# A change to a kernel

A Trainium2 kernel in raw Bass. Each change is traced through the code before it is run; then its result is given, and at the end why.

## The inputs

From the reference program:

~~~python
kernel_name = 'mk_sandwich_d1_jaxref_r4_e679bc'
_drawn_inputs = setup_inputs
def setup_inputs(seed: int=0):
    np.random.seed(seed)
    _w = jnp.asarray
    def _L0_attn_setup():
        import jax, jax.numpy as jnp
        import numpy as np
        HIDDEN = 512
        N_HEADS = 16
        HEAD_DIM = HIDDEN // N_HEADS
        BATCH = 2
        SEQ = 512
        key = jax.random.key(seed)
        ks = jax.random.split(key, 9)
        std = HIDDEN ** (-0.5)
        inp = {'hidden_states': jax.random.normal(ks[0], (BATCH, SEQ, HIDDEN), dtype=jnp.float32), 'q_w': jax.random.normal(ks[1], (HIDDEN, HIDDEN), dtype=jnp.float32) * std, 'k_w': jax.random.normal(ks[2], (HIDDEN, HIDDEN), dtype=jnp.float32) * std, 'v_w': jax.random.normal(ks[3], (HIDDEN, HIDDEN), dtype=jnp.float32) * std, 'o_w': jax.random.normal(ks[4], (HIDDEN, HIDDEN), dtype=jnp.float32) * std, 'q_b': jnp.zeros((HIDDEN,), dtype=jnp.float32), 'k_b': jnp.zeros((HIDDEN,), dtype=jnp.float32), 'v_b': jnp.zeros((HIDDEN,), dtype=jnp.float32), 'o_b': jnp.zeros((HIDDEN,), dtype=jnp.float32)}
        return inp
    _L0_attn_in = _L0_attn_setup()
    def _L0_ffn_setup():
        import jax, jax.numpy as jnp
        import numpy as np
        HIDDEN = 512
        INTER = 2048
        BATCH, LOCAL_SEQ = (2, 1024)
        key = jax.random.key(seed)
        k1, k2, k3 = jax.random.split(key, 3)
        h_shard = jax.random.normal(k1, (BATCH, LOCAL_SEQ, HIDDEN), dtype=jnp.float32)
        w_gate_up = jax.random.normal(k2, (2 * INTER, HIDDEN), dtype=jnp.float32) * 0.02
        w_down = jax.random.normal(k3, (HIDDEN, INTER), dtype=jnp.float32) * 0.02
        return {'h_shard': h_shard, 'w_gate_up': w_gate_up, 'w_down': w_down}
    _L0_ffn_in = _L0_ffn_setup()
    _d = {'L0_attn_hidden_states': _L0_attn_in['hidden_states'], 'L0_attn_q_w': _L0_attn_in['q_w'], 'L0_attn_k_w': _L0_attn_in['k_w'], 'L0_attn_v_w': _L0_attn_in['v_w'], 'L0_attn_o_w': _L0_attn_in['o_w'], 'L0_attn_q_b': _L0_attn_in['q_b'], 'L0_attn_k_b': _L0_attn_in['k_b'], 'L0_attn_v_b': _L0_attn_in['v_b'], 'L0_attn_o_b': _L0_attn_in['o_b'], 'L0_ffn_w_gate_up': _L0_ffn_in['w_gate_up'], 'L0_ffn_w_down': _L0_ffn_in['w_down']}
    _x0 = _d['L0_attn_hidden_states']
    _d['L0_attn_hidden_states'] = jax.random.normal(jax.random.fold_in(jax.random.key(seed), 1), (2, 1024, 512), dtype=_x0.dtype)
    del _x0
    return _d
def setup_inputs(seed=0):
    import zlib
    import numpy as np
    out = dict(_drawn_inputs(seed))
    spreads = {'L0_attn_q_b': (0.0, 0.1),
     'L0_attn_k_b': (0.0, 0.1),
     'L0_attn_v_b': (0.0, 0.1),
     'L0_attn_o_b': (0.0, 0.1)}
    factors = {}
    for name, (base, spread) in spreads.items():
        noise = np.random.default_rng([zlib.crc32(name.encode()), seed]).standard_normal(out[name].shape)
        drawn = base * np.exp(spread * noise) if base else spread * noise
        out[name] = jnp.asarray(drawn.astype(out[name].dtype))
    for name, factor in factors.items():
        out[name] = (out[name] * factor).astype(out[name].dtype)
    return out
~~~

## The kernel

This version passes the check below. Parts that the changes do not touch are left out, as marked.

~~~python
import concourse.bass as bass
from concourse import mybir
from contextlib import ExitStack
import numpy as np
F32 = mybir.dt.float32
F32R = mybir.dt.float32r
BF16 = mybir.dt.bfloat16
ALU = mybir.AluOpType
ACT = mybir.ActivationFunctionType
P = 128
BATCH, SEQ, HID = 2, 1024, 512
HEADS, HD = 16, 32
INTER = 2048
KT = HID // P
TT = SEQ // P
CH = 512
NCH = SEQ // CH
UNITS = HEADS // 2
QK_ROWS = 3 * HD
ROWS = QK_ROWS + 2
SCALE = float(1.0 / np.sqrt(np.float32(HD)))
MASKED = -1.0e30
EPS = 1e-5
RING = 4
X_SLOTS = 5
DMA = 16
CHUNKS = INTER // P
BLK = 512
BLOCKS = BATCH * SEQ // BLK
BT = BLK // P
GU = 2 * P
SETS = 2
HALF = P * TT // SETS
SET = ((0, 3, 4, 7), (1, 2, 5, 6))
FOUR = (slice(0, 4, 3), slice(1, 3))
ROUNDS = [
    [(0, 0, 4)],
    [(1, 1, 3), (3, 3, 1)],
    [(2, 2, 2), (6, 6, 2)],
    [(0, 4, 4)],
    [(1, 4, 4)],
    [(2, 4, 4)],
    [(3, 4, 4)],
    [(4, 4, 4)],
    [(5, 5, 3), (7, 7, 1)],
]
NR = len(ROUNDS)
assert all(sum(n for _, _, n in pieces) * P == CH for pieces in ROUNDS)
assert sum(n for pieces in ROUNDS for _, _, n in pieces) == TT * (TT + 1) // 2
DIAGONALS = [sum(kt == t for kt, t, _ in pieces) for pieces in ROUNDS]
FIRST = (0, 3)
LAST_OF_Q0, LAST_OF_K0 = 2, 6
EARLY_VALUES, LATE_VALUES = (0, 1, 3, 2, 4), (5, 6, 7, 8)
RINGED = [r for r in range(NR) if r not in FIRST]
P_SLOTS = 4
ADDED_AFTER = {0: 1, 1: 3, 3: 4, 4: 4, 2: 5, 5: 6, 6: 7, 7: 8, 8: 10}
NADD = 10
MAXES = [(0, 2, 1), (0, 3, 1), (1, 3, 1), (1, 2, 1), (1, 1, 1), (0, 0, 1), (0, 1, 1), (1, 0, 1),
         (1, 4, 2), (0, 5, 2), (1, 5, 2), (1, 6, 2), (0, 4, 2), (0, 6, 2), (0, 7, 2), (1, 7, 2)]
assert sorted(m[:2] for m in MAXES) == [(h, t) for h in range(2) for t in range(TT)]
M_STEP = 48
MAX_OFF = [sum(m[2] for m in MAXES[:n]) for n in range(len(MAXES))]
BANKS_MAX = sum(m[2] for m in MAXES)
NEEDS_REST = TT
EARLY = 6
SPLIT_K = 2
STACK_DMAS = 6
ALL_UNITS = BATCH * UNITS
LAG_X = 2
AHEAD_X = 6
PROJECT_AFTER = {TT - 1: ((0, 0),), TT: ((0, 1),), 2 * TT - 3: ((1, 0),)}
START, _v = [], 0
for _t in range(2 * TT):
    START.append(("X", _t))
    for _p in PROJECT_AFTER.get(_t, ()):
        START.append(("P", _p))
        START += [("pad", _p)] * _p[0]
    if _t >= AHEAD_X - 1 and _t not in PROJECT_AFTER and _v < TT:
        START.append(("V", _v))
        _v += 1
assert _v == TT
FIRST_BANKS = MAX_OFF[EARLY]
SUM_BANKS = 2
V_STEPS = (-1, -1, 0, 2, 4, 6, 8, 9)
LAG_T = (3, 3)
FIRST_CHUNKS = (("O", 3), ("T", 5))
MID = [("V", t) for t, _s in enumerate(V_STEPS) if _s < 0]
END = []
for _seq, _lag in ((MID, LAG_T[0]), (END, LAG_T[1])):
    for _t in range(TT + _lag):
        if _t < TT:
            _seq.append(("O", _t))
        if _t >= _lag:
            _seq.append(("T", _t - _lag))
        if _seq is MID and _t in V_STEPS:
            _seq.append(("V", V_STEPS.index(_t)))
BEFORE_SUMS = V_STEPS.count(-1)
def has_sums(g):
    return g >= 0 and g % UNITS > 0
def use_body(g):
    use = len(START)
    for before in range(-1, g):
        use += (NCH if before >= 0 else 0) + (BANKS_MAX if before + 1 < ALL_UNITS else 0) + SUM_BANKS * has_sums(before)
        if before >= 0 and before % UNITS == UNITS - 1:
            use += SUM_BANKS + len(MID)
    return use
def use_of_max(g, n):
    return use_body(g - 1) + (NCH if g else 0) + MAX_OFF[n] + (SUM_BANKS * has_sums(g - 1) if n >= EARLY else 0)
def use_of_rows(g):
    return use_body(g)
def use_of_sums(g):
    if g % UNITS < UNITS - 1:
        return use_body(g + 1) + NCH + (FIRST_BANKS if g + 2 < ALL_UNITS else 0)
    if g + 1 < ALL_UNITS:
        return USE_MID + BEFORE_SUMS
    return use_body(g) + NCH + SUM_BANKS
USE_MID = use_body(UNITS) - SUM_BANKS - len(MID)
USE_END = use_of_sums(ALL_UNITS - 1) + 2
USES = USE_END + len(END)
assert use_body(0) % 2 == 0
def late_of(g, c):
    return 1 if g == 1 else 2 + NCH * (g - 2) + c
def use_of_p(g, c):
    return START.index(("P", (g, c)))
def use_of_xt(e):
    return START.index(("X", e))
def use_of(kind, b, t):
    if kind == "V" and b == 0:
        return START.index(("V", t))
    if kind == "V" or b == 0:
        n = MID.index((kind, t))
        return USE_MID + n + SUM_BANKS * (n >= BEFORE_SUMS)
    return USE_END + END.index((kind, t))
def scored(g, r, h):
    return 2 * (NR * g + r) + h + 1
def ring_slot(g, r):
    return (len(RINGED) * g + RINGED.index(r)) % P_SLOTS
def ring_before(g, r):
    n = len(RINGED) * g + RINGED.index(r) - P_SLOTS
    return (n // len(RINGED), RINGED[n % len(RINGED)]) if n >= 0 else None
def used(g, r):
    return 2 * g + (1 if r in EARLY_VALUES else 2)
def added(g, r):
    return NADD * g + ADDED_AFTER[r]
NORMS = 3 * BATCH * TT
ROOTS = 2 * TT + BATCH * (TT + 1)
def at(const, per, i):
    return const if i is None else i * per + const
def build(nc, x, qk_w, v_w, o_w, v_b, o_b, gu_w, dn_w, x1_dram, out):
    ctx = ExitStack()
    with ctx:
        def sb(stack, name, shape, dt=F32):
            return stack.enter_context(nc.sbuf_tensor(name, shape, dt))
        def sem(name):
            return ctx.enter_context(nc.semaphore(name))
        lead = sb(ctx, "lead", [P, 96])
        xt_hi = sb(ctx, "xt_hi", [P, BATCH, KT, SEQ], F32R)
        xt_lo = sb(ctx, "xt_lo", [P, BATCH, KT, SEQ], F32R)
        x_in = sb(ctx, "x_in", [P, X_SLOTS, HID])
        start = ExitStack()
        with start:
            vo_raw = sb(start, "vo_raw", [P, 2, KT, HID])
        att = ExitStack()
        with att:
            q_stack = sb(att, "q_stack", [P, 2, 2, SEQ], F32R)
            k_stack = sb(att, "k_stack", [P, 2, 2, SEQ], F32R)
            st_hi = sb(att, "st_hi", [P, NCH, CH], F32R)
            st_lo = sb(att, "st_lo", [P, NCH, CH], F32R)
            qk_raw = sb(att, "qk_raw", [P, KT * P])
            qk_hi = sb(att, "qk_hi", [P, 2, KT, P], F32R)
            qk_lo = sb(att, "qk_lo", [P, 2, KT, P], F32R)
            vw_hi = sb(att, "vw_hi", [P, KT, HID], F32R)
            vw_lo = sb(att, "vw_lo", [P, KT, HID], F32R)
            v = sb(att, "v", [P, TT, HID])
            attn = sb(att, "attn", [P, KT, SEQ])
            outs = sb(att, "outs", [P, HALF])
            v_bias = sb(att, "v_bias", [P, HID])
            ow_hi = sb(att, "ow_hi", [P, KT, HID], F32R)
            ow_lo = sb(att, "ow_lo", [P, KT, HID], F32R)
            firsts = sb(att, "firsts", [P, 2, 2, CH])
            p_sum = sb(att, "p_sum", [P, 2, SEQ])
            p_own = sb(att, "p_own", [P, 2, 2, CH])
            ident = sb(att, "ident", [P, P])
            ident_bf = sb(att, "ident_bf", [P, P], BF16)
            mask_q = sb(att, "mask_q", [P, SEQ], BF16)
            mask_k = sb(att, "mask_k", [P, 2, P], BF16)
            ones = sb(att, "ones", [P, HD])
            eps = sb(att, "eps", [P, 1])
            unused = sb(att, "unused", [P, 1])
            stats = sb(att, "stats", [P, BT, 6])
            mv = sb(att, "mv", [P, BT, 2])
            std = sb(att, "std", [P, BT])
            rstd = sb(att, "rstd", [P, BT])
            shift = sb(att, "shift", [P, BT])
            m_full = sb(att, "m_full", [P, TT, 2])
            inverse = sb(att, "inverse", [P, HALF // HD])
            qk_bias = sb(att, "qk_bias", [P, UNITS])
        p_ring = (x_in[:, 0:2], x_in[:, 2:4], p_own[:, 0], p_own[:, 1])
        o_bias = p_own[:, 0, 0]
        m_spread = x_in[:, 4, 0:TT * M_STEP].rearrange("p (t n) -> p t n", n=M_STEP)
        y, x1 = firsts[:, 0], firsts[:, 1]
        xn = p_sum.rearrange("p h (a n) -> p (h a) n", n=CH)[:, 0:2]
        ffn = ExitStack()
        with ffn:
            gu_raw = sb(ffn, "gu_raw", [P, 2, KT * GU])
            gu_hi = sb(ffn, "gu_hi", [P, 2, KT * GU], F32R)
            gu_lo = sb(ffn, "gu_lo", [P, 2, KT * GU], F32R)
            dn_raw = sb(ffn, "dn_raw", [P, 2, HID])
            dn_hi = sb(ffn, "dn_hi", [P, 2, HID], F32R)
            dn_lo = sb(ffn, "dn_lo", [P, 2, HID], F32R)
            silu = sb(ffn, "silu", [P, 2, BLK])
            h32 = sb(ffn, "h32", [P, 2, BLK])
            h_hi = sb(ffn, "h_hi", [P, 2, BLK], F32R)
            h_lo = sb(ffn, "h_lo", [P, 2, BLK], F32R)
            acc = sb(ffn, "acc", [P, BT, HID])
        ps = ctx.enter_context(nc.psum_tensor("ps", [P, 8, CH], F32))
        ps_cols = ps.rearrange("p b c -> p (b c)")
        ST_BANK, ACC_BANK, LATE_BANK = RING, RING + 2, RING + 3
        G_BANK, U_BANK = 4, 6
        consts_loaded = sem("consts_loaded")
        consts_made = sem("consts_made")
        x_loaded = [sem(f"x_loaded{s}") for s in range(X_SLOTS)]
        xn_ready = sem("xn_ready")
        y_ready = sem("y_ready")
        x1_ready = sem("x1_ready")
        x1_stored = [sem(f"x1_stored{s}") for s in range(2)]
        vo_loaded = [sem("vw_loaded"), sem("ow_loaded")]
        vo_hi_done = sem("vo_hi_done")
        vo_split = sem("vo_split")
        qk_loaded = sem("qk_loaded")
        qk_bias_loaded = sem("qk_bias_loaded")
        o_bias_loaded = sem("o_bias_loaded")
        qk_split = sem("qk_split")
        pool_hi = sem("pool_hi")
        bank_full = sem("bank_full")
        bank_free = sem("bank_free")
        late_full = sem("late_full")
        late_free = sem("late_free")
        xt_hi_ready = sem("xt_hi_ready")
        st_hi_ready = sem("st_hi_ready")
        q_loaded = [[sem(f"q_loaded{s}{c}") for c in range(NCH)] for s in range(2)]
        k_loaded = [[sem(f"k_loaded{s}{c}") for c in range(NCH)] for s in range(2)]
        m_ready = sem("m_ready")
        m_rows0 = sem("m_rows0")
        score_full = sem("score_full")
        p_ready = sem("p_ready")
        p_used = sem("p_used")
        p_added = sem("p_added")
        acc_read = sem("acc_read")
        half_normalised = sem("half_normalised")
        attn_split = sem("attn_split")
        attn_hi_ready = sem("attn_hi_ready")
        attn_last_split = sem("attn_last_split")
        var_ready = sem("var_ready")
        std_ready = sem("std_ready")
        dve = sem("dve")
        dve_unit = sem("dve_unit")
        qk_hi_done = sem("qk_hi_done")
        gu_hi_done = sem("gu_hi_done")
        dn_hi_done = sem("dn_hi_done")
        gu_loaded = [sem(f"gu_loaded{s}") for s in range(2)]
        dn_loaded = [sem(f"dn_loaded{s}") for s in range(2)]
        gu_split = sem("gu_split")
        dn_split = sem("dn_split")
        gu_full = sem("gu_full")
        silu_ready = sem("silu_ready")
        h_part = sem("h_part")
        h_ready = sem("h_ready")
        down_done = sem("down_done")
        out_full = sem("out_full")
        acc_out = sem("acc_out")
        rstd_ready = sem("rstd_ready")
        tile_normed = sem("tile_normed")
        out_ready = sem("out_ready")
        last_ready = sem("last_ready")
        out_stored = [sem(f"out_stored{s}") for s in range(2)]
        block = ctx.enter_context(nc.Block())
        @block.sync
        def _(sp):
            sp.dma_start(v_bias[:, :], v_b.partition_broadcast(P)).then_inc(consts_loaded, DMA)
            def load_x(n):
                before = n - X_SLOTS
                if before >= 4 * TT:
                    sp.wait_ge(out_ready, before - 4 * TT + 1)
                elif before >= 2 * TT:
                    sp.wait_ge(x1_ready, before - 2 * TT + 1)
                elif before >= 0:
                    sp.wait_ge(xn_ready, before + 1)
                e = n % (2 * TT)
                src = x1_dram if n >= 4 * TT else x
                sp.dma_start(x_in[:, n % X_SLOTS, :], src[e * P:(e + 1) * P, :]).then_inc(x_loaded[n % X_SLOTS], DMA)
            def load_qk(g):
                if g:
                    sp.wait_ge(qk_split, g)
                sp.dma_start(qk_raw[:, :], qk_w[g % UNITS][:, 0:KT * P]).then_inc(qk_loaded, DMA)
            def load_q(g, c):
                s = g % 2
                cols = slice(c * CH, (c + 1) * CH)
                for h in range(2):
                    for n, src in enumerate((st_hi, st_lo, st_hi)):
                        sp.dma_start(q_stack[n * HD:(n + 1) * HD, s, h, cols].bitcast(F32),
                                     src[h * HD:(h + 1) * HD, c, :].bitcast(F32)).then_inc(q_loaded[s][c], DMA)
            def load_k(g, c):
                s = g % 2
                cols = slice(c * CH, (c + 1) * CH)
                for h in range(2):
                    for n, src in enumerate((st_hi, st_hi, st_lo)):
                        sp.dma_start(k_stack[n * HD:(n + 1) * HD, s, h, cols].bitcast(F32),
                                     src[(2 + h) * HD:(3 + h) * HD, c, :].bitcast(F32)).then_inc(k_loaded[s][c], DMA)
# ... lines 310 to 322 left out
            def residual(b, extra):
                sp.wait_ge(p_used, 2 * UNITS * (b + 1))
                sp.wait_ge(p_added, NADD * UNITS * (b + 1))
                sp.dma_start(o_bias, o_b.partition_broadcast(P)).then_inc(o_bias_loaded, DMA)
                for t in range(X_SLOTS):
                    load_x((2 + b) * TT + t)
                for t in range(TT):
                    e = b * TT + t
                    sp.wait_ge(x1_ready, e + 1)
                    sp.dma_start(x1_dram[e * P:(e + 1) * P, :], x1[:, e % 2, :]).then_inc(x1_stored[e % 2], DMA)
                    if t + X_SLOTS < TT:
                        load_x((2 + b) * TT + t + X_SLOTS)
                    extra(t)
# ... lines 336 to 369 left out
            def of_turn(w, c, i):
                return w[c] if i is None else w[bass.ds(i * 2 + c, 1)].rearrange("a p n -> (a p) n")
            def load_gu(n, c, i=None):
                if n >= 2:
                    sp.wait_ge(gu_split, at(n - 1, 2, i))
                sp.dma_start(gu_raw[:, n % 2], of_turn(gu_w, c, i)).then_inc(gu_loaded[n % 2], DMA)
            def load_dn(n, c, i=None):
                if n >= 2:
                    sp.wait_ge(dn_split, at(n - 1, 2, i))
                sp.dma_start(dn_raw[:, n % 2], of_turn(dn_w, c, i)).then_inc(dn_loaded[n % 2], DMA)
# ... lines 380 to 382 left out
            def first_weights(t):
                for n in range(2):
                    if t == 2:
                        load_dn(n, n)
                    elif t == 5:
                        load_gu(2 + n, 2 + n)
# ... lines 389 to 391 left out
            def load_tiles(blk):
                for t in range(BT):
                    load_x(2 * BATCH * TT + blk * BT + t)
            def store(blk, t):
                e = blk * BT + t
                sp.dma_start(out[e * P:(e + 1) * P, :], acc[:, t, :]).then_inc(out_stored[e % 2], DMA)
# ... lines 398 to 442 left out
            def split(hi, lo, raw, done):
                nc.gpsimd.tensor_copy(hi, raw).then_inc(pool_hi, 1)
                made[0] += 1
                pool.wait_ge(pool_hi, made[0])
                nc.gpsimd.tensor_tensor(lo, raw, hi.bitcast(F32), ALU.subtract).then_inc(done, 1)
            def qk_rest(g):
                pool.wait_ge(qk_hi_done, g + 1)
                nc.gpsimd.tensor_tensor(qk_lo[:, g % 2], qk_raw[:, :], qk_hi[:, g % 2].bitcast(F32), ALU.subtract).then_inc(qk_split, 1)
            def add_up(g):
                def slot(r):
                    return p_ring[ring_slot(g, r)]
# ... lines 454 to 475 left out
            def split_attn(b, k):
                pool.wait_ge(bank_free, use_of_sums(b * UNITS + 2 * k + 1) + 2)
                split(xt_hi[:, b, k, :], xt_lo[:, b, k, :], attn[:, k, :], attn_split)
            def gu_rest(n, i=None):
                s = n % 2
                pool.wait_ge(gu_hi_done, at(n + 1, 2, i))
                nc.gpsimd.tensor_tensor(gu_lo[:, s], gu_raw[:, s], gu_hi[:, s].bitcast(F32), ALU.subtract).then_inc(gu_split, 1)
            def dn_rest(n, i=None):
                s = n % 2
                pool.wait_ge(dn_hi_done, at(n + 1, 2, i))
                nc.gpsimd.tensor_tensor(dn_lo[:, s], dn_raw[:, s], dn_hi[:, s].bitcast(F32), ALU.subtract).then_inc(dn_split, 1)
# ... lines 487 to 518 left out
            def add_x1(blk, t):
                e = blk * BT + t
                ex = 2 * BATCH * TT + e
                pool.wait_ge(tile_normed, blk * BT + t + 1)
                pool.wait_ge(x_loaded[ex % X_SLOTS], DMA * (ex // X_SLOTS + 1))
                nc.gpsimd.tensor_tensor(acc[:, t, :], x_in[:, ex % X_SLOTS, :], acc[:, t, :], ALU.add).then_inc(out_ready, 1)
            def weights_rest(n, i=None):
                gu_rest(n + 2, i)
                dn_rest(n + 1, i)
# ... lines 528 to 544 left out
            def root(norms, slot, tiles=1):
                act.wait_ge(var_ready, norms)
                nc.scalar.activation(std[:, slot:slot + tiles], mv[:, slot:slot + tiles, 1], ACT.Sqrt, bias=eps[:, :]).then_inc(std_ready, 1)
            def hi_of_xt(b, t, use):
                act.wait_ge(bank_full, use + 1)
                nc.scalar.activation(xt_hi[:, b, :, t * P:(t + 1) * P], ps[:, use % RING].rearrange("p (k c) -> p k c", k=KT),
                                     ACT.Copy).then_inc(xt_hi_ready, 1)
            def hi_of_proj(g, c, use=None):
                if use is None:
                    act.wait_ge(late_full, late_of(g, c))
                else:
                    act.wait_ge(bank_full, use + 1)
                bank = LATE_BANK if use is None else use % RING
                if g == 0 and c == 0:
                    act.wait_ge(qk_bias_loaded, DMA)
                if g >= 1:
                    act.wait_ge(q_loaded[(g - 1) % 2][c], DMA * STACK_DMAS * ((g - 1) // 2 + 1))
                    act.wait_ge(k_loaded[(g - 1) % 2][c], DMA * STACK_DMAS * ((g - 1) // 2 + 1))
                nc.scalar.activation(st_hi[:, c, :], ps[:, bank], ACT.Identity, bias=qk_bias[:, g % UNITS:g % UNITS + 1]).then_inc(st_hi_ready, 1)
            def hi_of_vo(n, hi):
                act.wait_ge(vo_loaded[n], DMA)
                nc.scalar.activation(hi[:, :, :], vo_raw[:, n], ACT.Copy).then_inc(vo_hi_done, 1)
            def hi_of_qk(g):
                s = g % 2
                act.wait_ge(qk_loaded, DMA * (g + 1))
                if g == 2:
                    act.wait_ge(bank_full, use_of_p(0, 1) + 1)
                elif g >= 3:
                    act.wait_ge(late_full, late_of(g - 2, 1))
                nc.scalar.activation(qk_hi[:, s].rearrange("p k n -> p (k n)"), qk_raw[:, :], ACT.Copy).then_inc(qk_hi_done, 1)
# ... lines 575 to 589 left out
            def copy_acc(g):
                act.wait_ge(p_used, 2 * (g + 1))
                if g:
                    act.wait_ge(bank_free, use_of_sums(g - 1) + SUM_BANKS)
                nc.scalar.activation(outs[:, :], ps[:, ACC_BANK], ACT.Copy).then_inc(acc_read, 1)
            def hi_of_attn(b, c):
                g = (b + 1) * UNITS - 1
                act.wait_ge(late_full, late_of(g, 1))
                if c == 0:
                    act.wait_ge(half_normalised, b + 1)
                else:
                    act.wait_ge(bank_free, use_of_sums(g) + 2)
                cols = slice(c * CH, (c + 1) * CH)
                nc.scalar.activation(xt_hi[:, b, KT - 1, cols], attn[:, KT - 1, cols], ACT.Copy).then_inc(attn_hi_ready, 1)
            def max_rows(g):
                use = use_of_rows(g)
                act.wait_ge(bank_full, use + NCH)
                first = use % RING * CH
                nc.scalar.activation(q_stack[QK_ROWS:ROWS, g % 2, 0], ps_cols[0:2, first:first + SEQ], ACT.Copy).then_inc(m_rows0, 1)
# ... lines 609 to 623 left out
            def residual(b, extra):
                lag = LAG_T[b]
                for t in range(TT + lag):
                    if t >= lag:
                        hi_of_xt(b, t - lag, use_of("T", b, t - lag))
                    if t <= TT:
                        slots = range(0 if t < TT else 1, 2 if t else 1)
                        root((2 + 2 * b) * TT + min(2 * t + 1, 2 * TT), slots[0], len(slots))
                    extra(t)
# ... lines 633 to 636 left out
                    root(e + 1, e % 2)
                if e >= LAG_X:
                    d = e - LAG_X
                    hi_of_xt(d // TT, d % TT, use_of_xt(d))
                    for g, c in PROJECT_AFTER.get(d, ()):
                        hi_of_proj(g, c, use_of_p(g, c))
                if e == 3:
                    hi_of_vo(0, vw_hi)
                elif e == 4:
                    hi_of_qk(0)
                elif e == 6:
                    hi_of_vo(1, ow_hi)
                elif e == 7:
                    hi_of_qk(1)
            hi_of_qk(2)
            hi_of_proj(1, 1)
            def hi_of_gu(n, i=None):
                s = n % 2
                act.wait_ge(gu_loaded[s], at(DMA * (n // 2 + 1), DMA, i))
                if n >= 2:
                    act.wait_ge(gu_full, at(2 * n - 2, 4, i))
                nc.scalar.activation(gu_hi[:, s], gu_raw[:, s], ACT.Copy).then_inc(gu_hi_done, 1)
            def hi_of_dn(n, i=None):
                s = n % 2
                act.wait_ge(dn_loaded[s], at(DMA * (n // 2 + 1), DMA, i))
                if n >= 2:
                    act.wait_ge(down_done, at(n - 1, 2, i))
                nc.scalar.activation(dn_hi[:, s], dn_raw[:, s], ACT.Copy).then_inc(dn_hi_done, 1)
            def silus(n, i=None):
                s = n % 2
                act.wait_ge(gu_full, at(2 * n + 1, 4, i))
                if n >= 2:
                    act.wait_ge(h_ready, at(n - 1, 2, i))
                nc.scalar.activation(silu[:, s, :], ps[:, G_BANK + s], ACT.Silu).then_inc(silu_ready, 1)
            def first_chunks(t):
                if t == 2:
                    hi_of_gu(1)
                elif t == 5:
                    hi_of_dn(0)
                elif TT <= t < TT + 2:
                    silus(t - TT)
            for b in range(BATCH):
                g0 = b * UNITS
                for s in range(2) if b else ():
                    act.wait_ge(x1_stored[s], DMA * b * TT // 2)
                nc.scalar.activation(unused[:, :], eps[:, :], ACT.Exp)
                for u in range(UNITS):
                    body(g0 + u)
                for c in range(NCH):
                    hi_of_attn(b, c)
                if b + 1 == BATCH:
                    hi_of_gu(0)
                residual(b, first_chunks if b + 1 == BATCH else lambda t: None)
            def chunk(n, i=None):
                if n >= 2:
                    silus(n, i)
                if n < BLOCKS * CHUNKS - 2:
                    hi_of_gu(n + 2, i)
                if n < BLOCKS * CHUNKS - 1:
                    hi_of_dn(n + 1, i)
            def norm(blk, t, src, dst=acc):
                nc.scalar.activation(dst[:, t, :], src[:, t, :], ACT.Identity, bias=shift[:, t:t + 1], scale=rstd[:, t:t + 1]).then_inc(tile_normed, 1)
            for blk in range(BLOCKS):
                n0 = blk * CHUNKS
                chunk(n0)
                chunk(n0 + 1)
                if blk:
                    root(NORMS + BT * blk, 0, BT)
                chunk(n0 + 2)
                if blk:
                    act.wait_ge(rstd_ready, blk)
                    norm(blk - 1, 0, acc)
                    norm(blk - 1, 1, acc)
                chunk(n0 + 3)
                if blk:
                    norm(blk - 1, 2, acc)
                    norm(blk - 1, 3, acc)
                with act.Fori(0, CHUNKS // 2 - 3) as i:
                    chunk(n0 + 4, i)
                    chunk(n0 + 5, i)
                chunk(n0 + CHUNKS - 2)
                chunk(n0 + CHUNKS - 1)
            done = NORMS + BT * (BLOCKS - 1)
            for t in range(BT):
                root(done + t + 1, t)
                if t:
                    act.wait_ge(rstd_ready, BLOCKS - 1 + t)
                    norm(BLOCKS - 1, t - 1, ps, ps if t == BT - 1 else acc)
        @block.vector
        def _(vec):
            n_dve = [0]
            def step(ins):
                n_dve[0] += 1
                ins.then_inc(dve, 1)
                vec.wait_ge(dve, n_dve[0])
            def moments(src, slot):
                step(nc.vector.bn_stats(stats[:, slot, :], src))
                nc.vector.bn_aggr(mv[:, slot, :], stats[:, slot, :]).then_inc(var_ready, 1)
            def centred(dst, src, slot):
                return nc.vector.tensor_scalar(dst, src, mv[:, slot, 0:1], rstd[:, slot:slot + 1], ALU.subtract, ALU.mult)
            def normed(dst, src, n, slot):
                vec.wait_ge(std_ready, n + 1)
                step(nc.vector.reciprocal(rstd[:, slot:slot + 1], std[:, slot:slot + 1]))
                return centred(dst, src, slot)
            tiles_lo = [0]
            def lo_of_xt(b, t, use):
                tiles_lo[0] += 1
                vec.wait_ge(xt_hi_ready, tiles_lo[0])
                cols = slice(t * P, (t + 1) * P)
                nc.vector.tensor_tensor(xt_lo[:, b, :, cols], ps[:, use % RING].rearrange("p (k c) -> p k c", k=KT),
                                        xt_hi[:, b, :, cols].bitcast(F32), ALU.subtract).then_inc(bank_free, 1)
            def lo_of_proj(g, c, use=None, banks=1):
                vec.wait_ge(st_hi_ready, NCH * g + c + 1)
                bank, free = (LATE_BANK, late_free) if use is None else (use % RING, bank_free)
                nc.vector.scalar_tensor_tensor(st_lo[:, c, :], ps[:, bank], qk_bias[:, g % UNITS:g % UNITS + 1], st_hi[:, c, :].bitcast(F32),
                                               ALU.add, ALU.subtract).then_inc(free, banks)
            def values(b, t):
                use = use_of("V", b, t)
                vec.wait_ge(bank_full, use + 1)
                if b and t == 0:
                    vec.wait_ge(p_used, 2 * UNITS * b)
                nc.vector.tensor_tensor(v[:, t, :], ps[:, use % RING], v_bias[:, :], ALU.add).then_inc(bank_free, 1)
            def maxima(g, tiles):
                for n in tiles:
                    h, t, banks = MAXES[n]
                    first = use_of_max(g, n)
                    vec.wait_ge(bank_full, first + banks)
                    scores = ps_cols[:, first % RING * CH:first % RING * CH + (t + 1) * P]
                    nc.vector.tensor_tensor_reduce(out=scores, in0=scores, in1=mask_q[:, SEQ - (t + 1) * P:], scale=1.0, scalar=MASKED,
                                                   op0=ALU.add, op1=ALU.max, accum_out=m_full[:, t, h:h + 1]).then_inc(bank_free, banks)
            def negated(g):
                use = use_of_rows(g)
                vec.wait_ge(bank_free, use)
                negative = ps[:, use % RING, 0:2 * TT].rearrange("p (t h) -> p t h", h=2)
                m_hi, m_lo = m_spread[:, :, 0:HD + 1:HD].bitcast(F32R), m_spread[:, :, 1:HD + 2:HD].bitcast(F32R)
                nc.vector.tensor_scalar(negative.bitcast(F32R), m_full[:, :, :], -1.0, None, ALU.mult).then_inc(dve_unit, 1)
                vec.wait_ge(dve_unit, g + 1)
                nc.vector.tensor_copy(m_hi, negative).then_inc(m_ready, 1)
                nc.vector.scalar_tensor_tensor(m_lo, m_full[:, :, :], -1.0, negative, ALU.mult, ALU.subtract).then_inc(m_ready, 1)
            def max_rows(g):
                use = use_of_rows(g)
                vec.wait_ge(bank_full, use + NCH)
                first = use % RING * CH
                nc.vector.tensor_copy(q_stack[QK_ROWS:ROWS, g % 2, 1], ps_cols[HD:HD + 2, first:first + SEQ]).then_inc(bank_free, NCH)
            def normalise(g, c):
                use, w = use_of_sums(g), HALF // NCH
                cols = slice(c * w, (c + 1) * w) if c is not None else slice(0, HALF)
                fours = slice(c, c + 1) if c is not None else slice(0, NCH)
                vec.wait_ge(bank_full, use + SUM_BANKS)
                vec.wait_ge(acc_read, g + 1)
                sums = ps[:, use % RING, cols]
                columns = ps[:, (use + 1) % RING, cols]
                vec.wait_ge(bank_free, use)
                blocks = w // HD if c is not None else HALF // HD
                step(nc.vector.transpose(columns, sums))
                step(nc.vector.reciprocal(inverse[:, 0:blocks], columns.rearrange("p (b r) -> p b r", r=HD)[:, :, 0]))
                step(nc.vector.transpose(sums, inverse[:, 0:blocks].unsqueeze(2).broadcast_to([P, blocks, HD])))
                to = attn[(g % 2) * 2 * HD:(g % 2 + 1) * 2 * HD, g % UNITS // 2].rearrange("p (a f n) -> p a f n", f=4, n=P)
                for half in range(SETS):
                    part = slice(half * 2 * HD, (half + 1) * 2 * HD)
                    done = nc.vector.tensor_tensor(to[:, fours, FOUR[half]], outs[part, cols].rearrange("p (a f n) -> p a f n", f=2, n=P),
                                                   ps[part, use % RING, cols].rearrange("p (a f n) -> p a f n", f=2, n=P), ALU.mult)
                if c == 0:
                    done.then_inc(half_normalised, 1)
                else:
                    done.then_inc(bank_free, SUM_BANKS)
            def lo_of_attn(b, c):
                vec.wait_ge(attn_hi_ready, NCH * b + c + 1)
                cols = slice(c * CH, (c + 1) * CH)
                nc.vector.tensor_tensor(xt_lo[:, b, KT - 1, cols], attn[:, KT - 1, cols], xt_hi[:, b, KT - 1, cols].bitcast(F32),
                                        ALU.subtract).then_inc(attn_last_split, 1)
            def body(g):
                ahead, projected = g + 1 < ALL_UNITS, g + 2 < ALL_UNITS
                negated(g)
                max_rows(g)
                if ahead:
                    maxima(g + 1, range(EARLY))
                if projected:
                    lo_of_proj(g + 2, 0)
                if has_sums(g):
                    normalise(g - 1, None)
                if ahead:
                    maxima(g + 1, range(EARLY, len(MAXES) - 4))
                if projected:
                    lo_of_proj(g + 2, 1)
                if ahead:
                    maxima(g + 1, range(len(MAXES) - 4, len(MAXES)))
            def hidden(n, i=None):
                s = n % 2
                vec.wait_ge(silu_ready, at(n + 1, 2, i))
                vec.wait_ge(gu_full, at(2 * n + 2, 4, i))
                nc.vector.tensor_tensor(h32[:, s, :], ps[:, U_BANK + s], silu[:, s, :], ALU.mult).then_inc(h_part, 1)
                vec.wait_ge(h_part, at(2 * n + 1, 4, i))
                if n >= 2:
                    vec.wait_ge(down_done, at(n - 1, 2, i))
                nc.vector.tensor_copy(h_hi[:, s, :], h32[:, s, :]).then_inc(h_part, 1)
                vec.wait_ge(h_part, at(2 * n + 2, 4, i))
                nc.vector.tensor_tensor(h_lo[:, s, :], h32[:, s, :], h_hi[:, s, :].bitcast(F32), ALU.subtract).then_inc(h_ready, 1)
            def residual(b):
                lag = LAG_T[b]
                for t in range(TT + lag):
                    e, e1 = b * TT + t, b * TT + t - 1
                    first, second = t < TT, 1 <= t <= TT
                    if first:
                        use = use_of("O", b, t)
                        vec.wait_ge(bank_full, use + 1)
                        if t == 0:
                            vec.wait_ge(o_bias_loaded, DMA * (b + 1))
                        nc.vector.tensor_tensor(y[:, e % 2, :], ps[:, use % RING], o_bias, ALU.add).then_inc(bank_free, 1)
                    if t >= lag:
                        lo_of_xt(b, t - lag, use_of("T", b, t - lag))
                    if b + 1 < BATCH and t in V_STEPS:
                        values(b + 1, V_STEPS.index(t))
                    if second:
                        vec.wait_ge(x1_ready, e1 + 1)
                        nc.vector.bn_stats(stats[:, 1, :], x1[:, e1 % 2, :]).then_inc(dve, 1)
                        n_dve[0] += 1
                        second_stats = n_dve[0]
                    if first:
                        vec.wait_ge(bank_free, use + 1)
                        nc.vector.bn_stats(stats[:, 0, :], y[:, e % 2, :]).then_inc(dve, 1)
                        n_dve[0] += 1
                    if second:
                        vec.wait_ge(dve, second_stats)
                        nc.vector.bn_aggr(mv[:, 1, :], stats[:, 1, :]).then_inc(var_ready, 1)
                    if first:
                        vec.wait_ge(dve, n_dve[0])
                        nc.vector.bn_aggr(mv[:, 0, :], stats[:, 0, :]).then_inc(var_ready, 1)
                    if t <= TT:
                        slots = slice(0 if first else 1, 2 if second else 1)
                        vec.wait_ge(std_ready, 2 * TT + b * (TT + 1) + t + 1)
                        step(nc.vector.reciprocal(rstd[:, slots], std[:, slots]))
                    if first:
                        centred(y[:, e % 2, :], y[:, e % 2, :], 0).then_inc(y_ready, 1)
                    if second:
                        centred(xn[:, e1 % 2, :], x1[:, e1 % 2, :], 1).then_inc(xn_ready, 1)
                    if b + 1 == BATCH and t > TT:
                        hidden(t - TT - 1)
            vec.wait_ge(consts_loaded, DMA)
            vec.wait_ge(consts_made, 1)
            n = 0
            for e in range(2 * TT + LAG_X):
                if e < 2 * TT:
                    vec.wait_ge(x_loaded[e % X_SLOTS], DMA * (e // X_SLOTS + 1))
                    moments(x_in[:, e % X_SLOTS, :], e % 2)
                if 1 <= e <= 2 * TT:
                    d = e - 1
                    normed(xn[:, d % 2, :], x_in[:, d % X_SLOTS, :], d, d % 2).then_inc(xn_ready, 1)
                while e >= LAG_X and n < len(START):
                    kind, t = START[n]
                    n += 1
                    if kind == "X":
                        lo_of_xt(t // TT, t % TT, use_of_xt(t))
                        if t < 2 * TT - 1:
                            break
                    if kind == "V":
                        values(0, t)
                    if kind == "P":
                        lo_of_proj(*t, use_of_p(*t), banks=1 + t[0])
            maxima(0, range(len(MAXES)))
            lo_of_proj(1, 1)
            for b in range(BATCH):
                g0 = b * UNITS
                if b:
                    vec.wait_ge(attn_split, (KT - 1) * b)
                for u in range(UNITS):
                    body(g0 + u)
                for t in range(BEFORE_SUMS if b + 1 < BATCH else 0):
                    values(b + 1, t)
                for c in range(NCH):
                    normalise(g0 + UNITS - 1, c)
                    lo_of_attn(b, c)
                residual(b)
            def invert(t, tiles=1):
                step(nc.vector.reciprocal(rstd[:, t:t + tiles], std[:, t:t + tiles]))
                for n in range(t, t + tiles):
                    done = nc.vector.tensor_scalar(shift[:, n:n + 1], mv[:, n, 0:1], rstd[:, n:n + 1], -1.0, ALU.mult, ALU.mult)
                done.then_inc(rstd_ready, 1)
            def take_over(blk):
                vec.wait_ge(down_done, CHUNKS * (blk + 1))
                for s in range(2) if blk else ():
                    vec.wait_ge(out_stored[s], DMA * blk * BT // 2)
                for t in range(BT):
                    nc.vector.tensor_copy(acc[:, t, :], ps[:, t]).then_inc(acc_out, 1)
                vec.wait_ge(acc_out, BT * (blk + 1))
                for t in range(BT):
                    moments(acc[:, t, :], t)
            for blk in range(BLOCKS):
                n0 = blk * CHUNKS
                if blk:
                    hidden(n0)
                    take_over(blk - 1)
                    hidden(n0 + 1)
                    vec.wait_ge(std_ready, ROOTS + blk)
                    invert(0, BT)
                with vec.Fori(0, CHUNKS // 2 - 1) as i:
                    hidden(n0 + 2, i)
                    hidden(n0 + 3, i)
            last = BT - 1
            def x1_of(t):
                ex = 2 * BATCH * TT + (BLOCKS - 1) * BT + t
                vec.wait_ge(x_loaded[ex % X_SLOTS], DMA * (ex // X_SLOTS + 1))
                return x_in[:, ex % X_SLOTS, :]
            def inverted(t):
                vec.wait_ge(std_ready, ROOTS + BLOCKS + t)
                invert(t)
            for t in range(BT):
                vec.wait_ge(out_full, t + 1)
                moments(ps[:, t], t)
                if 1 <= t < last:
                    inverted(t - 1)
            vec.wait_ge(var_ready, NORMS + BT * BLOCKS)
            step(nc.vector.tensor_scalar(ps[:, last], ps[:, last], mv[:, last, 0:1], None, ALU.subtract))
            inverted(last - 1)
            vec.wait_ge(std_ready, ROOTS + BLOCKS + last)
            step(nc.vector.reciprocal(rstd[:, last:BT], std[:, last:BT]))
            nc.vector.scalar_tensor_tensor(acc[:, last, :], ps[:, last], rstd[:, last:BT], x1_of(last), ALU.mult, ALU.add).then_inc(last_ready, 1)
            vec.wait_ge(tile_normed, BT * BLOCKS - 1)
            nc.vector.tensor_tensor(acc[:, last - 1, :], ps[:, last - 1], x1_of(last - 1), ALU.add).then_inc(last_ready, 1)
        @block.tensor
        def _(pe):
            def three(dst, hi, lo, r_hi, r_lo, start, stop):
                nc.tensor.matmul(dst, hi, r_hi, start=start, stop=False)
                nc.tensor.matmul(dst, hi, r_lo, start=False, stop=False)
                return nc.tensor.matmul(dst, lo, r_hi, start=False, stop=stop)
            def ring(use):
                if use >= RING:
                    pe.wait_ge(bank_free, use - RING + 1)
                return ps[:, use % RING]
            def transpose_x(n, use):
                pe.wait_ge(xn_ready, n + 1)
                bank = ring(use)
                for k in range(KT):
                    last = nc.tensor.transpose(bank[:, k * P:(k + 1) * P], xn[:, n % 2, k * P:(k + 1) * P], ident[:, :])
                last.then_inc(bank_full, 1)
            def tokens_by_weights(b, t, hi, lo, use):
                bank = ring(use)
                cols = slice(t * P, (t + 1) * P)
                for k in range(KT):
                    last = three(bank, xt_hi[:, b, k, cols], xt_lo[:, b, k, cols], hi[:, k, :], lo[:, k, :], k == 0, k == KT - 1)
                last.then_inc(bank_full, 1)
            def project(g, c, ks=range(KT), use=None, banks=1):
                s, b = g % 2, g // UNITS
                if c == 0 and ks[0] == 0:
                    pe.wait_ge(qk_split, g + 1)
                if use is None:
                    if ks[0] == 0 and late_of(g, c) > 1:
                        pe.wait_ge(late_free, late_of(g, c) - 1)
                    bank, full = ps[:, LATE_BANK], late_full
                else:
                    bank, full = ring(use), bank_full
                cols = slice(c * CH, (c + 1) * CH)
                for k in ks:
                    last = three(bank, qk_hi[:, s, k, :], qk_lo[:, s, k, :], xt_hi[:, b, k, cols], xt_lo[:, b, k, cols],
                                 k == 0, k == KT - 1)
                if ks[-1] == KT - 1:
                    last.then_inc(full, banks)
            def first_pass(g, n):
                s = g % 2
                if n in (0, NEEDS_REST):
                    pe.wait_ge(q_loaded[s][n // NEEDS_REST], DMA * STACK_DMAS * (g // 2 + 1))
                    pe.wait_ge(k_loaded[s][n // NEEDS_REST], DMA * STACK_DMAS * (g // 2 + 1))
                h, t, banks = MAXES[n]
                use = use_of_max(g, n)
                ring(use + banks - 1)
                for half in range(banks):
                    bank = ps[:, (use + half) % RING]
                    width = min(CH, (t + 1) * P - half * CH)
                    last = nc.tensor.matmul(bank[:, 0:width], q_stack[0:QK_ROWS, s, h, t * P:(t + 1) * P],
                                            k_stack[0:QK_ROWS, s, h, half * CH:half * CH + width], start=True, stop=True)
                last.then_inc(bank_full, banks)
            def transpose_maxima(g):
                pe.wait_ge(m_ready, 2 * (g + 1))
                use = use_of_rows(g)
                ring(use + NCH - 1)
                for t in range(TT):
                    at_col = use % RING * CH + t * P
                    last = nc.tensor.transpose(ps_cols[:, at_col:at_col + P], x_in[:, 4, t * M_STEP:t * M_STEP + P], ident[:, :])
                last.then_inc(bank_full, NCH)
            def scores(g, r):
                s = g % 2
                if r == 0:
                    pe.wait_ge(m_rows0, g + 1)
                    pe.wait_ge(bank_free, use_of_rows(g) + NCH)
                for h in range(2):
                    bank = ps[:, ST_BANK + h]
                    if g or r:
                        pe.wait_ge(p_ready, scored(g, r, h) - 2)
                    at_col, diagonals = 0, []
                    for kt, t, n in ROUNDS[r]:
                        if kt == t:
                            diagonals.append(at_col)
                        last = nc.tensor.matmul(bank[:, at_col:at_col + n * P], k_stack[0:ROWS, s, h, kt * P:(kt + 1) * P],
                                                q_stack[0:ROWS, s, h, t * P:(t + n) * P], start=at_col == 0, stop=not DIAGONALS[r])
                        at_col += n * P
                    if len(diagonals) == 1:
                        last = nc.tensor.matmul(bank[:, diagonals[0]:diagonals[0] + P], ident_bf[:, :], mask_k[:, 0], start=False, stop=True)
                    elif diagonals:
                        first, apart = (ST_BANK + h) * CH + diagonals[0], diagonals[1] - diagonals[0]
                        blocks = ps_cols[:, first:first + 2 * apart].rearrange("p (a n) -> p a n", n=apart)[:, :, 0:P]
                        last = nc.tensor.matmul(blocks, ident_bf[:, :], mask_k[:, :, :], start=False, stop=True)
                    last.then_inc(score_full, 1)
            def values(g, rounds):
                u = g % UNITS
                if rounds is EARLY_VALUES:
                    if u == 0:
                        pe.wait_ge(bank_free, use_of("V", g // UNITS, TT - 1) + 1)
                    if g:
                        pe.wait_ge(acc_read, g)
                pe.wait_ge(p_ready, scored(g, max(rounds), 1))
                for r in rounds:
                    p = firsts[:, FIRST.index(r)] if r in FIRST else p_ring[ring_slot(g, r)]
                    at_tile = 0
                    for kt, t, n in ROUNDS[r]:
                        for half in range(SETS):
                            mine = [q for q in range(t, t + n) if q in SET[half]]
                            if not mine:
                                continue
                            j, jn = SET[half].index(mine[0]), len(mine)
                            assert jn <= 2
                            skip, apart = at_tile + mine[0] - t, mine[-1] - mine[0] or 1
                            for h in range(2):
                                rows = slice((half * 2 + h) * HD, (half * 2 + h + 1) * HD)
                                moving = p[:, h].rearrange("p (j n) -> p j n", n=P)[:, skip:skip + (jn - 1) * apart + 1:apart]
                                last = nc.tensor.matmul(ps[rows, ACC_BANK, j * P:(j + jn) * P], v[:, kt, (u * 2 + h) * HD:(u * 2 + h + 1) * HD], moving,
                                                        start=r == 0, stop=r == NR - 1 and kt == (7, 5)[half])
                        at_tile += n
                last.then_inc(p_used, 1)
            def total(g):
                use = use_of_sums(g)
                bank = ring(use)
                pe.wait_ge(p_added, NADD * (g + 1))
                for half in range(SETS):
                    for h in range(2):
                        rows = slice((half * 2 + h) * HD, (half * 2 + h + 1) * HD)
                        moving = p_sum[:, h].rearrange("p (a f n) -> p a f n", f=4, n=P)[:, :, FOUR[half]]
                        last = nc.tensor.matmul(bank[rows, :], ones[:, :], moving, start=True, stop=True)
                last.then_inc(bank_full, SUM_BANKS)
            def body(g):
                ahead, projected = g + 1 < ALL_UNITS, g + 2 < ALL_UNITS
                def maxima_of_next(*tiles):
                    for n in tiles if ahead else ():
                        first_pass(g + 1, n)
                def project_next(c, *ks):
                    if projected:
                        project(g + 2, c, ks)
                project_next(0, 0)
                if has_sums(g):
                    values(g - 1, LATE_VALUES)
                transpose_maxima(g)
                project_next(0, 1)
# ... lines 1088 to 1111 left out
                maxima_of_next(11)
                values(g, EARLY_VALUES)
                scores(g, 6)
                maxima_of_next(12, 13)
# ... lines 1116 to 1119 left out
            def residual(b, order, extra):
                for n, (kind, t) in enumerate(order):
                    if kind == "V":
                        tokens_by_weights(b + 1, t, vw_hi, vw_lo, use_of("V", b + 1, t))
                    elif kind == "O":
                        if t == 0:
                            pe.wait_ge(attn_split, (KT - 1) * (b + 1))
                        if t % (TT // NCH) == 0:
                            pe.wait_ge(attn_last_split, NCH * b + t // (TT // NCH) + 1)
                        tokens_by_weights(b, t, ow_hi, ow_lo, use_of("O", b, t))
                    else:
                        transpose_x(2 * TT + b * TT + t, use_of("T", b, t))
                    extra(kind, t)
            def gate_and_up(blk, n, i=None):
                s = n % 2
                b, cols = blk * BLK // SEQ, slice(blk * BLK % SEQ, blk * BLK % SEQ + BLK)
                pe.wait_ge(gu_split, at(n + 1, 2, i))
                if n >= 2:
                    pe.wait_ge(h_ready, at(n - 1, 2, i))
                for part, bank in enumerate((G_BANK, U_BANK)):
                    for k in range(KT):
                        w = slice(k * GU + part * P, k * GU + (part + 1) * P)
                        last = three(ps[:, bank + s], gu_hi[:, s, w], gu_lo[:, s, w], xt_hi[:, b, k, cols], xt_lo[:, b, k, cols], k == 0, k == KT - 1)
                    last.then_inc(gu_full, 1)
# ... lines 1144 to 1157 left out
            def first_chunks(kind, t):
                if (kind, t) in FIRST_CHUNKS:
                    pe.wait_ge(acc_read, ALL_UNITS)
                    pe.wait_ge(p_ready, 2 * NR * ALL_UNITS)
                    pe.wait_ge(late_free, late_of(ALL_UNITS - 1, 1))
                    gate_and_up(0, FIRST_CHUNKS.index((kind, t)))
# ... lines 1164 to 1183 left out
            for b in range(BATCH):
                for u in range(UNITS):
                    body(b * UNITS + u)
                values((b + 1) * UNITS - 1, LATE_VALUES)
                if b + 1 < BATCH:
                    residual(b, MID[:BEFORE_SUMS], lambda kind, t: None)
                total((b + 1) * UNITS - 1)
                if b + 1 < BATCH:
                    residual(b, MID[BEFORE_SUMS:], lambda kind, t: None)
                else:
                    residual(b, END, first_chunks)
# ... lines 1195 to 1216 left out
def kernel(**inputs):
# ... lines 1218 to 1239 left out
    args = [nc.dram_tensor(k, v.shape, _mybir.dt.from_np(v.dtype), kind="ExternalInput").ap() for k, v in arrays.items()]
    x1 = nc.dram_tensor("x1_dram", (BATCH * SEQ, HID), _mybir.dt.float32, kind="Internal").ap()
    out = nc.dram_tensor("out", (BATCH * SEQ, HID), _mybir.dt.float32, kind="ExternalOutput").ap()
# ... lines 1243 to 1246 left out
~~~

## The check

Each version is built for the chip and then run in the instruction-level simulator with its race detector on. The run must end, and the outputs must be finite and agree with the reference within bounds. A version can fail by a data race, a semaphore race, a deadlock, NaN or inf, wrong values, a read of memory that it has not written, or a refusal by the build. The simulator fills memory that was never written with NaN and refuses most reads of bytes that still belong to an earlier tile. The race detector takes semaphore waits and drains, with what follows from them, as order. Queue order serves between TensorE's matmuls and transposes, except in the row-tile case below; on another engine it does not order a compute instruction's write after an earlier compute instruction's read, whatever the distance. It also counts as data races, when nothing orders them, two engines on one PSUM bank and 32-partition quadrant, reads included; two matmuls from different row tiles of one tiling mode into one bank and quadrant; and two Pool instructions in which different Q7 cores both read or both write the same 16 partitions, the cores being counted from each operand's start partition. A wait on an engine's compute instruction covers its earlier compute instructions. Most reads of SBUF or PSUM bytes last written under another tensor's name are refused, padding included.

## Change 1, to the kernel above

~~~diff
--- before.py
+++ after.py
@@ -81,7 +81,7 @@
 assert _v == TT
 FIRST_BANKS = MAX_OFF[EARLY]
 SUM_BANKS = 2
-V_STEPS = (-1, -1, 0, 2, 4, 6, 8, 9)
+V_STEPS = (-1, -1, -1, 2, 4, 6, 8, 9)
 LAG_T = (3, 3)
 FIRST_CHUNKS = (("O", 3), ("T", 5))
 MID = [("V", t) for t, _s in enumerate(V_STEPS) if _s < 0]
@@ -94,7 +94,7 @@
             _seq.append(("T", _t - _lag))
         if _seq is MID and _t in V_STEPS:
             _seq.append(("V", V_STEPS.index(_t)))
-BEFORE_SUMS = V_STEPS.count(-1)
+BEFORE_SUMS = 2
 def has_sums(g):
     return g >= 0 and g % UNITS > 0
 def use_body(g):
~~~

### Trace

1. The diff has two hunks.
 - `V_STEPS` entry 2 goes from `0` to `-1`. This changes the order list `MID`, and through it `use_of`, the ring banks (`use % RING`), `bank_full` and `bank_free`. It also changes the tests `t in V_STEPS` in the `MID` construction and in the vector `residual`.
 - `BEFORE_SUMS` goes from `V_STEPS.count(-1)`, which was 2, to the constant 2. It touches `use_of`, `use_of_sums(7)`, `MID[:BEFORE_SUMS]` and `MID[BEFORE_SUMS:]` on PE, and the `values` loop on the vector engine.

2. `MID` is built by hand.
 - The opening comprehension now gives V0, V1, V2.
 - At t=0 it appends O0 and no V. At t=1 it appends O1. At t=2 it appends O2 and V3. At t=3 it appends O3 and T0. V4 comes at t=4, V5 at 6, V6 at 8, V7 at 9.
 - All eight V entries are present once, so `len(MID)` stays 24. No `MID.index` lookup fails.

3. Ring numbering:
 - `len(START)` is 16 X, 8 V, 3 P and 1 pad, which is 28, so `use_body(0)` is 28+24 = 52, even, and its assertion holds.
 - `use_body(1)` is 78. Six steps of 28 give `use_body(7)` = 246, and `use_body(8)` = 246+28+2+24 = 300.
 - `USE_MID` = 300-2-24 = 274.
 - V0 has use 274, V1 has 275, and the sums have 276 and 277. V2 has n=2, so its use is 274+2+2 = 278. O0 is 279, O1 280, O2 281, V3 282, O3 283.

4. Does PE follow those numbers? `residual(b, MID[:BEFORE_SUMS], ...)` issues V0 and V1. `total(7)` uses `use_of_sums(7)` = 276 and adds 2 to `bank_full`. `MID[BEFORE_SUMS:]` then begins with V2 at 278 and O0 at 279. Production matches the numbering: `bank_full` reaches 279 after V2 and 280 after O0.

5. Which vector instruction consumes V2?
 - Before the sums, `for t in range(BEFORE_SUMS if b + 1 < BATCH else 0): values(b + 1, t)` runs `values(1, 0)` and `values(1, 1)` only.
 - Inside `residual`, the call is `if b + 1 < BATCH and t in V_STEPS: values(b + 1, V_STEPS.index(t))`, with t from 0 to 10. The matching t are 2, 4, 6, 8, 9, giving tiles 3, 4, 5, 6, 7.
 - `values(1, 2)` is never issued. The old version reached it at t=0.
 So `v[:, 2, :]` keeps batch 0's data and the `bank_free` increment for use 278 is missing.

6. Is the missing increment met before stale values matter? Follow `bank_free` on the vector engine.
 - After body 7 it is 274. After V0 and V1 it is 276.
 - `normalise(7, 0)` waits `bank_free` >= 276, which holds, and increments `half_normalised`. `normalise(7, 1)` adds `SUM_BANKS`, giving 278. ACT's `hi_of_attn` wait for 276+2 = 278 passes, and `lo_of_attn` completes.
 - In `residual(0)` at t=0, `vec.wait_ge(bank_full, use + 1)` wants 280, which PE supplies. The add into `y` then increments `bank_free` to 279.
 - At t=0 there is no `lo_of_xt`, no `values`, and `second` is false.
 - Next comes `vec.wait_ge(bank_free, use + 1)` with use=279. It wants 280 and the value is 279.

7. Can anything else supply the 280th increment? Every printed increment of `bank_free` sits in the vector stream, behind this wait. Pool has no PSUM access, and the printed ACT instructions increment other semaphores. `exps` and parts of `body` are left out, but the passing numbering already counts one release per use, and the old count reached exactly 280 here with V2 included. There is no spare release.

8. How do the others stop? PE issues O1 (280) needing 277, O2 needing 278, and V3 (282) needing 279, which is met. V3 overwrites V2's bank 2, which has no reader, and O0's bank 3 is untouched. O3 (283) needs `bank_free` 280 and blocks. ACT blocks in `root`, since `var_ready` never advances for this step. SP waits for `x1_ready`.

9. Is a race met earlier? V2's matmuls take bank 278%4 = 2, last used by use 274, guarded by `ring(278)` waiting for 275, which means V0 was read. O0 takes bank 3 after a wait for 276, covering V1. Both are ordered. All printed increments of `bank_free` come from one engine, so no ambiguous semaphore pairing appears.

10. Weighing: the stale `v` tile would give wrong batch 1 results, but batch 1 is never reached. The certain first fault is the vector engine waiting for 280 with only 279 available, on any schedule. The forecast is a deadlock.

Verdict before the run: it deadlocks (chance of passing: 2 in 100).

### Result

The version deadlocked.

~~~text
DeadlockException: Deadlock detected!
simulate(): machine quiescent with 54 timeline(s) still parked — deadlock:
  core 0 I-1262: parked on SemWait { wait: SyncWait { sync_type: semaphore, id: 108, ant_name: Some("y_ready"), wait_mode: sem_ge_imm, wait_value: Some(1), wait_reg: None }, receive_overhead_ns: 35 }
  core 0 I-2437: parked on SemWait { wait: SyncWait { sync_type: semaphore, id: 146, ant_name: Some("var_ready"), wait_mode: sem_ge_imm, wait_value: Some(17), wait_reg: None }, receive_overhead_ns: 8 }
[cut]
~~~

## Trying a fix

Steps 5 and 6 found this: `values(1, 2)` is never issued. `var_ready` 17 is ACT's first residual `root`; `y_ready` 1 also sits behind the stuck vector wait. The message is cut before that wait. A repair must read V2 after the sums and before O0.

~~~diff
--- before.py
+++ after.py
@@ -907,4 +907,6 @@
                     normalise(g0 + UNITS - 1, c)
                     lo_of_attn(b, c)
+                for t in range(BEFORE_SUMS, V_STEPS.count(-1)) if b + 1 < BATCH else ():
+                    values(b + 1, t)
                 residual(b)
             def invert(t, tiles=1):
~~~

The new loop runs `values(1, 2)` once, taking `bank_free` from 278 to 279, so O0 brings it to 280 as its wait requires. The early increment does not disturb ACT's wait for 278: it follows the increments that this wait counts on the same engine, and `lo_of_attn(0, 1)` first waits for what ACT does after that wait. The `v` tile is free because `values(1, 0)` waited for `p_used` 16. The left-out lines are the remaining risk, and a small one, since use totals stay unchanged. Chance of passing: 94 in 100.

The patched version passed the check.

The run confirms that reading V2 between the sums and O0 clears the deadlock, with no race and no wrong values; the patched version was not run on a chip. The added loop cures the fault, since it supplies the release and fills `v[:, 2, :]`. It gives up no part of the change: V2 keeps its place in `MID`, and the vector engine now reads it ahead of the `y` add for O0. The try's "must" holds only for the numbering that `BEFORE_SUMS = 2` gives: with `BEFORE_SUMS` equal to `V_STEPS.count(-1)`, which is now 3, V2 would be both numbered and read before the sums.

## Why change 1 failed

The rule comes from the code: every use that PE numbers needs one release, issued in the numbered order. Before the change, entry 2 of `V_STEPS` was 0, so `t in V_STEPS` reached `values(1, 2)` at t=0, right after O0, as `MID` had it. A chip would hang too, since the semaphore wait is unsatisfiable. That is not run.

The trace in hindsight. The forecast of a deadlock was right. Step 5 found the missing call and step 6 carried it to the wait that cannot be met; both hold, as does the numbering of step 3 on recount. Step 7 set aside the left-out `exps` and `body` lines by an argument from the count. The stale tile named in steps 5 and 10 is absent from the patched version, because the same added loop writes it.

To carry over. When a change edits a schedule table that feeds a producer's order and a consumer's loops, or a constant derived from that table, list each entry's consumer call and count the releases up to the first wait after the moved entry.
